# A change to a kernel

A Trainium2 kernel in raw Bass. Each change is traced through the code before it is run; then its result is given, and at the end why.

## The inputs

From the reference program:

~~~python
kernel_name = 'mk_seq_postln_d1_jaxref_r8_0a2040'
~~~

The reference program's inputs, by name, type and shape:

~~~text
L0_attn_x: float32 [8, 512, 128]
L0_attn_wq: float32 [128, 128]
L0_attn_w_down: float32 [128, 64]
L0_attn_wk_up: float32 [64, 128]
L0_attn_wv_up: float32 [64, 128]
L0_attn_wo: float32 [128, 128]
L0_ffn_norm_weight: float32 [128]
L0_ffn_router_w: float32 [8, 128]
L0_ffn_sw1: float32 [128, 512]
L0_ffn_sb1: float32 [512]
L0_ffn_sw2: float32 [512, 128]
L0_ffn_sb2: float32 [128]
L0_ffn_ew1: float32 [8, 128, 512]
L0_ffn_eb1: float32 [8, 512]
L0_ffn_ew2: float32 [8, 512, 128]
L0_ffn_eb2: float32 [8, 128]
~~~

## The kernel

This version passes the check below. Parts that the changes do not touch are left out, as marked.

~~~python
from contextlib import ExitStack
import numpy as np
import concourse.bass as bass
from concourse import mybir
F32 = mybir.dt.float32
BF16 = mybir.dt.bfloat16
F32R = mybir.dt.float32r
U32 = mybir.dt.uint32
ACT = mybir.ActivationFunctionType
ALU = mybir.AluOpType
AXIS_X = mybir.AxisListType.X
P = 128
N_HEAD = 16
PAGE = 32
ROPE_THETA = 10000.0
TOPK = 2
LN_EPS = 1e-5
RMS_EPS = 1e-8
TOPK_EPS = 1e-6
HALF = 64
PARTS = 3
TERMS = [(0, 0), (0, 1), (0, 2), (1, 0), (1, 1), (2, 0)]
MASK_BIG = -1.0e38
class Engine:
    def __init__(self, engine):
        self.engine, self.past = engine, {}
    def wait_ge(self, sem, value):
        if value > self.past.get(sem.name, 0):
            self.past[sem.name] = value
            self.engine.wait_ge(sem, value)
def due(starts, step, offset=0):
    return [b for b, first in starts.items() if first + offset == step]
def build(nc, x, xT_in, wq2, w_downT, wkv_up, wo, norm_weight, router_wT, sw1, sw2, sb2, b1T_in,
          ew1, ew2, eb2, rope_cos, rope_sin, stack_rows, identb_in, ident_in,
          before_in, prior_in, region_in, thresholds_in, upto_in, tile_index_in, token_in, out):
    B, T, E = x.shape
    L = w_downT.shape[0]
    D = E // N_HEAD
    NE, _, H = ew1.shape
    assert E == P and D == 8 and T == 512
    QT = T // P
    NT = B * QT
    HT = H // P
    NP = N_HEAD // 2
    GH = 4
    NG = N_HEAD // GH
    PPB = P // PAGE
    N_MASK = QT * (PPB - 1)
    ROWS_CONST = PARTS + N_MASK
    ROW_TERM = PARTS
    ROW_MASK = ROW_TERM + D * len(TERMS)
    DEPTH = ROW_MASK + N_MASK
    assert DEPTH <= HALF
    SCALE = 1.0 / float(np.sqrt(D))
    VW = 32
    PAIR = 2 * D
    SLOTS = 10
    LAG = 34
    NSTACK = 3
    FT = 2 * P
    ROWS = NT * P + FT
    N_TILES = NT * P * TOPK // FT + NE - 1
    MAX_E_TILES = NT * P // FT
    NPROB = 12
    N_SHARED = NT // 2
    ROW_W = E + 4
    GROUPS = B * NG
    PER_B = NG * SLOTS
    PER_H = PER_B // 2
    STEPS = GROUPS * SLOTS + LAG + 10
    PROJECT = {b: PER_B * b - 63 for b in range(B)}
    LOADS = {b: PER_B * b - 36 for b in range(B)}
    MAXIMA = {(b, half): PER_B * b + PER_H * (half + 1) for b in range(B) for half in range(2)}
    VALUES = {b: PER_B * b + 12 for b in range(B)}
    FINISH = {b: PER_B * (b + 2) for b in range(B)}
    SPLIT = {f: STEPS - 6 + 2 * f for f in range(NE + 1)}
    SHARED = {m: STEPS + 7 * m for m in range(N_SHARED)}
    PLAIN, COS, SWAPPED, SIN = (0, 12), (2, 14), (2, 15), (4, 17)
    ROPE, HIGH, REST1, MID, LOW, STORE = (5, 18), (8, 20), (10, 22), (11, 23), (12, 24), (14, 26)
    HEADS, SHARES_OF, ATTN_T, ATTN_T_OUT = (4, 6), (6, 8), 14, 16
    WO, ADD, STATS, AGGR, NORM, XN = 27, 29, (30, 32), 33, 34, 45
    XN_T, XN_T_OUT, XN_LO, ROUTER, GATE, TOKEN = 49, 51, 53, 64, 65, 43
    ABOVE, TIES, CHOOSE, RANK, PICK, SHARES, AHEAD, ROWS_OF, SCATTER = 75, 76, 77, 79, 81, 82, 83, 84, 85
    PLAN = FINISH[B - 1] + SCATTER
    LAST = SHARED[N_SHARED - 1] + 6
    spare = {}
    for step in range(PROJECT[0], LAST):
# ... lines 88 to 112 left out
    for step in range(PROJECT[0], LAST):
# ... lines 114 to 126 left out
    with ctx:
        def sb(name, shape, dt=F32, side="left"):
            return ctx.enter_context(nc.sbuf_tensor(name, shape, dt, side=side))
        def sem(name):
            return ctx.enter_context(nc.semaphore(name))
        psum = ctx.enter_context(nc.psum_tensor("psum", [P, 8, 512], F32))
        EXP_BANKS, MAX_BANKS, PV_BANK, MISC_BANKS = (0, 1, 2), (3, 4), 5, (6, 7)
        x_tok = sb("x_tok", [P, NT, E])
        ident = sb("ident", [P, P])
# ... lines 136 to 143 left out
        token = sb("token", [P, NT])
# ... lines 145 to 151 left out
        tile_index = sb("tile_index", [P, N_TILES, NE])
        row_of = sb("row_of", [P, TOPK, NT], U32)
        minus_half = sb("minus_half", [P, QT])
        before = sb("before", [P, NE, NE])
        W = H + HT * E
        Q_WORDS = K_WORDS = NP * T // 2
        S_WORDS = Q_WORDS + K_WORDS
        recycled = sb("recycled", [P, max(2 * S_WORDS, (NE + 1) * W)])
        w_sb = recycled[:, 0:(NE + 1) * W].rearrange("p (f w) -> p f w", w=W)
        FIRST_FFNS = S_WORDS // W
        xnT_hi = sb("xnT_hi", [P, NT, P], F32R)
        xnT_lo = sb("xnT_lo", [P, NT, P], F32R)
        outT = sb("outT", [P, 2, T])
        rsum = sb("rsum", [P, 2 * N_HEAD])
        attn = sb("attn", [P, QT, E])
        attnT = sb("attnT", [P, T])
        stats = sb("stats", [P, QT, 6])
        moments = sb("moments", [P, QT, 2])
        rstd = sb("rstd", [P, QT])
        rms = sb("rms", [P, QT])
        xn = [sb(f"xn{i}", [P, QT, ROW_W]) for i in range(2)]
        xnT = sb("xnT", [P, T])
        gate = sb("gate", [P, QT, NE])
        above = sb("above", [P, QT, NE, NE])
        equal = sb("equal", [P, QT, NE, NE])
        rank = sb("rank", [P, QT, NE])
        chosen = sb("chosen", [P, 2 * QT - 1, NE], BF16)
        row_all = sb("row_all", [P, QT, NE])
        picked = sb("picked", [P, 2 * TOPK, QT, NE])
        row_f = sb("row_f", [P, TOPK, QT])
        gsum = sb("gsum", [P, QT])
        share = sb("share", [P, TOPK, QT])
        att = ExitStack()
        def asb(name, shape, dt=F32):
            return att.enter_context(nc.sbuf_tensor(name, shape, dt))
# ... lines 187 to 193 left out
        V_BLOCK = GH * VW + PAIR
# ... lines 195 to 234 left out
        scr_qk = nc.dram_tensor("scr_qk", [B, 2, PARTS, P, T], BF16, kind="Internal").ap()
        xs_dram = nc.dram_tensor("xs_dram", [NE * ROWS + FT, ROW_W], F32, kind="Internal").ap()
        ys_dram = nc.dram_tensor("ys_dram", [TOPK * NT * P + 3 * FT, E], F32, kind="Internal").ap()
        scr_m = nc.dram_tensor("scr_m", [B, 2, PARTS * N_HEAD // 2, T], BF16, kind="Internal").ap()
# ... lines 239 to 254 left out
        s_pv, s_outT = sem("pv"), sem("outT")
        s_norm, s_mom, s_first = (sem(n) for n in ("norm", "mom", "first_k"))
        s_route, s_rows = sem("route"), sem("rows")
        s_scatter = [sem(f"scatter{i}") for i in range(2)]
        s_whi, s_wlo = sem("w_hi"), sem("w_lo")
        s_plan, s_table = sem("plan"), sem("table")
        s_regend, s_pad, s_padtile, s_token = sem("region_end"), sem("pad"), sem("pad_tile"), sem("token")
# ... lines 262 to 270 left out
        pe, act, dve, pool, sp = (Engine(e) for e in (nc.tensor, nc.scalar, nc.vector, nc.gpsimd, nc.sync))
        N_LATE = 16 * 16
        N_ROWS = 16 * 6
        def pool_did(*key):
            return s_pool, pooled[key] + 1
        def spare_bank(key):
            return psum[:, MISC_BANKS[spare[key] % 2], :]
        def full(key):
            return s_full[spare[key] % 2], spare[key] // 2 + 1
        def freed(key):
            return s_free[spare[key] % 2], spare[key] // 2 + 1
        def bank_before(key):
            return s_free[spare[key] % 2], spare[key] // 2
        def load_of(b):
            return 16 * 26 * (b // NSTACK + 1)
        def maxima_of(b, half):
            return 32 * (2 * (b // NSTACK) + half + 1)
        def probs_at(G, s):
            return (G * SLOTS + s) % NPROB
        PV_PIECES = [(0, 0, 2 * P), (0, 2 * P, T), (1, P, 5 * P // 2), (1, 5 * P // 2, T), (3, 3 * P, T), (2, 2 * P, T)]
        def pv_of_slot(G, s):
            return 6 * G + (2 if s < GH else 5 if s < 2 * GH else 6)
        def exp_plan(g, s):
            if s < GH:
                return [(g * GH + (s ^ 1), 0, 0)]
            if s < 2 * GH:
                return [(g * GH + (s - GH ^ 1), 1, 0), (g * GH + (s - GH ^ 1), 3, 3 * P)]
            return [(g * GH + (2 * GH + 1 - s) + 2 * i, 2, 2 * P * i) for i in range(2)]
        def max_plan(g, s):
            if s < GH:
                return [(g * GH + s, 3, 0)]
            if s < 2 * GH:
                return [(g * GH + s - GH, 2, 0), (g * GH + s - GH, 0, 3 * P)]
            return [(g * GH + (s - 2 * GH) + 2 * i, 1, 2 * P * i) for i in range(2)]
        def scores_at(step):
            return (*divmod(step - LAG, SLOTS), *divmod(step, SLOTS))
        pair_of = lambda m: slice(2 * m, 2 * m + 2)
        rows_of = lambda dram, first: dram[bass.ds(first, FT), :].rearrange("(j p) e -> p j e", p=P)
        def after_attention(engine):
            engine.wait_ge(*full(("rank", B - 1)))
            engine.wait_ge(*freed(("router", B - 1)))
            engine.wait_ge(s_rows, B)
            engine.wait_ge(*pool_did("xn_lo", B - 1))
            engine.wait_ge(s_outT, GROUPS // 2)
        def sync_program():
            dma = nc.sync.dma_start
            def load_xT(b):
                dma(xT[b % NSTACK][:, :], xT_in[b]).then_inc(s_xT[b % NSTACK], 16)
            def place_rows(i):
                bf = lambda s, first, n: (stack_rows[s, first:first + n, :].bitcast(BF16).unsqueeze(1)
                                          .broadcast_to([n, NP, T]))
                for hp in range(2):
                    r = HALF * hp
                    dma(k_stack[i][r:r + PARTS, :, :], bf(1, 0, PARTS)).then_inc(s_rows_in[i], 16)
                    dma(k_stack[i][r + ROW_MASK:r + DEPTH, :, :], bf(1, PARTS, N_MASK)).then_inc(s_rows_in[i], 16)
                    dma(q_stack[i][r + ROW_MASK:r + DEPTH, :, :], bf(0, PARTS, N_MASK)).then_inc(s_rows_in[i], 16)
# ... lines 327 to 342 left out
            def load_weights(ffns):
                for f in ffns:
                    w1, w2 = (sw1, sw2) if f == 0 else (ew1[f - 1], ew2[f - 1])
                    dma(w_sb[:, f, 0:H], w1).then_inc(s_weights, 16)
                    dma(w_sb[:, f, H:W].rearrange("p (t o) -> p t o", o=E),
                        w2.rearrange("(t p) o -> p t o", p=P)).then_inc(s_weights, 16)
# ... lines 349 to 357 left out
            for step in range(PROJECT[0], LAST):
# ... lines 359 to 373 left out
                for b in due(VALUES, step, 2):
                    if b + NSTACK < B:
                        sp.wait_ge(*full(("values", b)))
                        load_xT(b + NSTACK)
                if step == LOADS[0] + 1:
                    place_rows(1)
                    load_xT(2)
                if step == PER_H + 5:
                    dma(ident[:, :], ident_in).then_inc(s_late, 16)
                    for dst, src in ((wo_sb[:, :], wo), (nw_col[:, :], norm_weight.rearrange("(p a) -> p a", a=1)),
                                     (rwT_raw[:, :], router_wT), (b1T[:, :], b1T_in),
                                     (b2_rows[:, 0, :],
                                      sb2.rearrange("(a n) -> a n", a=1).broadcast_to([P, E])),
                                     (b2_rows[:, 1:, :], eb2.unsqueeze(0).broadcast_to([P, NE, E])),
                                     (token[:, :], token_in), (before[:, :, :], before_in),
                                     (prior[:, :], prior_in.bitcast(BF16)), (region[:, :], region_in),
                                     (thresholds[:, :, :], thresholds_in), (upto[:, :, :], upto_in),
                                     (tile_index[:, :, :], tile_index_in)):
# ... lines 392 to 398 left out
                if step == LAG + PER_B * (B - 2):
                    sp.wait_ge(s_exp_full, PER_B * (B - 2))
                    load_weights(range(FIRST_FFNS))
                    load_weights(range(2 * FIRST_FFNS, NE + 1))
                if step == LAG + PER_B * (B - 1):
                    sp.wait_ge(s_exp_full, PER_B * (B - 1))
                    load_weights(range(FIRST_FFNS, 2 * FIRST_FFNS))
            sp.wait_ge(s_padtile, 1)
            dma(rows_of(xs_dram, NE * ROWS), pad[:, :, :]).then_inc(s_pad, 16)
            sp.wait_ge(s_regend, 1)
            for e_ in range(NE):
                first = nc.sync.value_load(region_end[0:1, e_:e_ + 1], min_val=0, max_val=NE * ROWS - FT)
                dma(rows_of(xs_dram, first), pad[:, :, :]).then_inc(s_pad, 16)
            after_attention(sp)
            for u in range(N_TILES):
                sp.wait_ge(s_table, 1)
                row = nc.sync.value_load(table[0:1, 1, u:u + 1], min_val=0, max_val=NE * ROWS)
                sp.wait_ge(s_pad, 16 * (NE + 1))
                for i in range(2):
                    sp.wait_ge(s_scatter[i], 16 * TOPK * QT * (B // 2))
                sp.wait_ge(s_turn, u - 2)
                sp.wait_ge(s_meta, 5 * (u - 2))
                dma(x_in[u % 3][:, :, :], rows_of(xs_dram, row)).then_inc(s_xs[u % 3], 16)
            for r in range(3):
                sp.wait_ge(s_ys[r], 16 * 2 * len(range(r, N_TILES, 3)))
            sp.wait_ge(s_o, N_SHARED + N_TILES)
            sp.wait_ge(s_w2, N_TILES)
            sp.wait_ge(s_wlo, NE + 1)
            for b in range(B):
                for k in range(TOPK):
# ... lines 429 to 436 left out
        def tensor_program():
# ... lines 438 to 488 left out
            def hidden(n, w, xh, xl):
                for i in range(2):
                    bank = psum[:, (2 * n + i) % 4, :]
                    pe.wait_ge(s_g, 2 * (n - 2) + i + 1)
                    for c in range(2):
                        at = slice((2 * i + c) * P, (2 * i + c + 1) * P)
                        dst = bank[:, c * FT:(c + 1) * FT]
                        mm(dst, w[:, 0, at], xh, start=True, stop=False)
                        mm(dst, w[:, 0, at], xl, start=False, stop=False)
                        ins = mm(dst, w[:, 1, at], xh, start=False, stop=True)
                    ins.then_inc(s_hid, 1)
            def project_out(n, w2):
                bank = psum[:, 4 + n % 2, :]
                pe.wait_ge(s_g, 2 * n + 2)
                pe.wait_ge(s_y, n - 1)
                for j in range(2):
                    for t4 in range(HT):
                        ins = mm(bank[:, j * P:(j + 1) * P], g_f[n % 2][:, t4, j * P:(j + 1) * P], w2[:, t4, :],
                                 start=(t4 == 0), stop=(t4 == HT - 1))
                ins.then_inc(s_o, 1)
            for step in range(PROJECT[0], LAST):
# ... lines 510 to 573 left out
                for b in due(FINISH, step, WO):
                    key = ("wo", b)
                    pe.wait_ge(*bank_before(key))
                    pe.wait_ge(*freed(("attnT", b)))
                    for j in range(QT):
                        ins = mm(spare_bank(key)[:, j * P:(j + 1) * P], attnT[:, j * P:(j + 1) * P],
                                 wo_sb[:, :], start=True, stop=True)
                    ins.then_inc(full(key)[0], 1)
                for b in due(FINISH, step, XN_T):
                    key = ("xnT", b)
                    pe.wait_ge(*bank_before(key))
                    pe.wait_ge(*pool_did("xn", b))
                    for j in range(QT):
                        ins = turn(spare_bank(key)[:, j * P:(j + 1) * P], xn[b % 2][:, j, 0:E], ident[:, :])
                    ins.then_inc(full(key)[0], 1)
                for b in due(FINISH, step, ROUTER):
                    key = ("router", b)
                    pe.wait_ge(*bank_before(key))
                    pe.wait_ge(s_setup, 1)
                    pe.wait_ge(*freed(("xnT", b)))
                    for j in range(QT):
                        ins = mm(spare_bank(key)[:, j * NE:(j + 1) * NE], xnT[:, j * P:(j + 1) * P],
                                 rwT[:, :], start=True, stop=True)
                    ins.then_inc(full(key)[0], 1)
                for b in due(FINISH, step, RANK):
                    key = ("rank", b)
# ... lines 600 to 635 left out
        def scalar_program():
            activate = nc.scalar.activation
            def relu(n, bias):
                for t4 in range(HT):
                    k, c = divmod(t4, 2)
                    act.wait_ge(s_hid, 2 * n + k + 1)
                    act.wait_ge(s_o, n - 1)
                    ins = activate(g_f[n % 2][:, t4, :], psum[:, (2 * n + k) % 4, c * FT:(c + 1) * FT],
                                   ACT.Relu, bias=bias(t4))
                    if c == 1:
                        ins.then_inc(s_g, 1)
            for step in range(PROJECT[0], LAST):
# ... lines 648 to 683 left out
                for b in due(FINISH, step, ATTN_T_OUT):
                    act.wait_ge(*full(("attnT", b)))
                    if b >= 1:
                        act.wait_ge(*full(("wo", b - 1)))
                    activate(attnT[:, :], spare_bank(("attnT", b)), ACT.Copy).then_inc(freed(("attnT", b))[0], 1)
                for b in due(FINISH, step, XN_T_OUT):
                    act.wait_ge(*full(("xnT", b)))
                    if b >= 1:
                        act.wait_ge(*pool_did("xn_lo", b - 1))
                    activate(xnT[:, :], spare_bank(("xnT", b)), ACT.Copy)
                    activate(xnT_hi[:, b * QT:(b + 1) * QT, :].rearrange("p q t -> p (q t)"),
                             spare_bank(("xnT", b)), ACT.Copy).then_inc(freed(("xnT", b))[0], 1)
                for b in due(FINISH, step, TOKEN):
                    act.wait_ge(s_late, N_LATE)
                    act.wait_ge(s_scatter[b % 2], 16 * TOPK * QT * (b // 2))
                    activate(xn[b % 2][:, :, E + 1], token[:, b * QT:(b + 1) * QT], ACT.Copy).then_inc(s_token, 1)
                for b in due(FINISH, step, GATE):
                    act.wait_ge(*full(("router", b)))
                    activate(gate[:, :, :].rearrange("p q n -> p (q n)"),
                             spare_bank(("router", b))[:, 0:QT * NE], ACT.Exp, scale=-1.0
                             ).then_inc(freed(("router", b))[0], 1)
                for f in due(SPLIT, step):
                    act.wait_ge(s_weights, 16 * 2 * (NE + 1))
# ... lines 707 to 710 left out
                    for s_ in range(2):
                        act.wait_ge(s_store[s_], 16 * B)
                    activate(w1_split[:, f, 0, :], w_sb[:, f, 0:H], ACT.Copy, scale=nw_col[:, 0:1]).then_inc(s_whi, 1)
                for m in due(SHARED, step, 1):
                    relu(m, lambda t4: b1T[:, t4:t4 + 1])
# ... lines 716 to 731 left out
        def vector_program():
# ... lines 733 to 766 left out
            for step in range(PROJECT[0], LAST):
# ... lines 768 to 826 left out
                if step == PROJECT[0] + ROPE[1]:
                    dve.wait_ge(*freed(("plain", 0, 1)))
                    dve.wait_ge(*freed(("swapped", 0, 1)))
                    v.tensor_tensor(turned[1][:, :], turned[1][:, :], raw[1][:, :], ALU.add).then_inc(s_first, 1)
                if step == PROJECT[0] + REST1[1]:
                    dve.wait_ge(s_high, 2)
                    v.tensor_tensor(raw[1][:, :], turned[1][:, :], parts[1][:, 0, :], ALU.subtract).then_inc(s_first, 1)
                    dve.wait_ge(s_first, 2)
                    v.tensor_copy(parts[1][:, 1, :], raw[1][:, :]).then_inc(s_first, 1)
                    dve.wait_ge(s_first, 3)
                    v.tensor_tensor(parts[1][:, 2, :], raw[1][:, :], parts[1][:, 1, :], ALU.subtract
                                    ).then_inc(s_first, 1)
                for c in range(2):
                    for b in due(FINISH, step, SHARES_OF[c]):
                        key = ("heads", b, c)
                        heads = spare_bank(key).rearrange("p (h c) -> p h c", c=PAIR)
                        dve.wait_ge(*full(key))
                        if c or b:
                            dve.wait_ge(*freed(("heads", b, 0) if c else ("heads", b - 1, 1)))
                        v.reciprocal(rsum[:, :], heads[:, :, D]).then_inc(s_norm, 1)
                        dve.wait_ge(s_norm, 2 * b + c + 1)
                        if b:
                            dve.wait_ge(*full(("attnT", b - 1)))
                        v.tensor_tensor(attn[:, 2 * c:2 * c + 2, :].rearrange("p j (h d) -> p (j h) d", d=D),
                                        heads[:, :, 0:D], rsum[:, :].unsqueeze(2).broadcast_to([P, 2 * N_HEAD, D]),
                                        ALU.mult).then_inc(freed(key)[0], 1)
                for b in due(FINISH, step, ADD):
                    rows = x_tok[:, b * QT:(b + 1) * QT, :]
                    dve.wait_ge(*full(("wo", b)))
                    v.tensor_tensor(rows, spare_bank(("wo", b)).rearrange("p (q e) -> p q e", q=QT), rows, ALU.add
                                    ).then_inc(freed(("wo", b))[0], 1)
                for k in range(2):
                    for b in due(FINISH, step, STATS[k]):
                        dve.wait_ge(*freed(("wo", b)))
                        if b:
                            dve.wait_ge(*pool_did("norm", b - 1, 5 + QT))
                        for j in (2 * k, 2 * k + 1):
                            v.bn_stats(stats[:, j, :], x_tok[:, b * QT + j, :]).then_inc(s_mom, 1)
                for b in due(FINISH, step, AGGR):
                    dve.wait_ge(s_mom, 2 * QT * b + QT)
                    for j in range(QT):
                        v.bn_aggr(moments[:, j, :], stats[:, j, :]).then_inc(s_mom, 1)
                for b in due(FINISH, step, ABOVE):
                    mine = gate[:, :, :].unsqueeze(3).broadcast_to([P, QT, NE, NE])
                    other = gate[:, :, :].unsqueeze(2).broadcast_to([P, QT, NE, NE])
                    dve.wait_ge(*freed(("router", b)))
                    v.tensor_scalar(gate[:, :, :], gate[:, :, :], 1.0, None, ALU.add).then_inc(s_route, 1)
                    dve.wait_ge(s_route, 19 * b + 1)
                    v.reciprocal(gate[:, :, :], gate[:, :, :]).then_inc(s_route, 1)
                    dve.wait_ge(s_route, 19 * b + 2)
                    v.tensor_tensor(above[:, :, :, :], other, mine, ALU.is_gt).then_inc(s_route, 1)
                    v.tensor_tensor(equal[:, :, :, :], other, mine, ALU.is_equal).then_inc(s_route, 1)
                for b in due(FINISH, step, TIES):
                    earlier = before[:, :, :].unsqueeze(1).broadcast_to([P, QT, NE, NE])
                    dve.wait_ge(s_route, 19 * b + 4)
                    v.tensor_tensor(equal[:, :, :, :], equal[:, :, :, :], earlier, ALU.mult).then_inc(s_route, 1)
                    dve.wait_ge(s_route, 19 * b + 5)
                    v.tensor_tensor(above[:, :, :, :], above[:, :, :, :], equal[:, :, :, :], ALU.add
                                    ).then_inc(s_route, 1)
                for b in due(FINISH, step, CHOOSE):
                    dve.wait_ge(s_route, 19 * b + 6)
                    v.tensor_reduce(rank[:, :, :], above[:, :, :, :], AXIS_X, ALU.add).then_inc(s_route, 1)
                    dve.wait_ge(s_route, 19 * b + 7)
                    v.tensor_scalar(chosen[:, QT - 1:, :], rank[:, :, :], float(TOPK), None, ALU.is_lt
                                    ).then_inc(s_route, 1)
                for b in due(FINISH, step, PICK):
                    tiles = slice(b * QT, (b + 1) * QT)
                    dve.wait_ge(s_route, 19 * b + 7)
                    for k in range(TOPK):
                        v.scalar_tensor_tensor(out=picked[:, k, :, :], in0=rank[:, :, :], scalar=float(k),
                                               in1=gate[:, :, :], op0=ALU.is_equal, op1=ALU.mult
                                               ).then_inc(s_route, 1)
                    dve.wait_ge(s_route, 19 * b + 10)
                    v.tensor_reduce(share[:, :, :], picked[:, 0:TOPK, :, :], AXIS_X, ALU.add
                                    ).then_inc(s_route, 1)
                for b in due(FINISH, step, SHARES):
                    dve.wait_ge(s_route, 19 * b + 11)
                    v.tensor_tensor(gsum[:, :], share[:, 0, :], share[:, 1, :], ALU.add).then_inc(s_route, 1)
                    dve.wait_ge(s_route, 19 * b + 12)
                    v.tensor_scalar(gsum[:, :], gsum[:, :], TOPK_EPS, None, ALU.add).then_inc(s_route, 1)
                    dve.wait_ge(s_route, 19 * b + 13)
                    v.reciprocal(gsum[:, :], gsum[:, :]).then_inc(s_route, 1)
                    dve.wait_ge(s_route, 19 * b + 14)
                    v.tensor_tensor(share[:, :, :], share[:, :, :],
                                    gsum[:, :].unsqueeze(1).broadcast_to([P, TOPK, QT]), ALU.mult
                                    ).then_inc(s_route, 1)
                for b in due(FINISH, step, AHEAD):
                    bank = spare_bank(("rank", b))
                    ahead = bank[:, 0:QT * NE].rearrange("p (q n) -> p q n", n=NE)
                    dve.wait_ge(*full(("rank", b)))
                    dve.wait_ge(s_setup, 1)
                    if b:
                        dve.wait_ge(*freed(("rank", b - 1)))
                    v.tensor_tensor(row_all[:, :, :], ahead, filled[:, :].unsqueeze(1).broadcast_to([P, QT, NE]),
                                    ALU.add).then_inc(s_route, 1)
                    dve.wait_ge(s_route, 19 * b + 16)
                    v.tensor_tensor(filled[:, :], bank[:, P:P + NE], filled[:, :], ALU.add
                                    ).then_inc(freed(("rank", b))[0], 1)
                for b in due(FINISH, step, ROWS_OF):
                    tiles = slice(b * QT, (b + 1) * QT)
                    dve.wait_ge(s_route, 19 * b + 16)
                    for k in range(TOPK):
                        v.scalar_tensor_tensor(out=picked[:, TOPK + k, :, :], in0=rank[:, :, :], scalar=float(k),
                                               in1=row_all[:, :, :], op0=ALU.is_equal, op1=ALU.mult
                                               ).then_inc(s_route, 1)
                    dve.wait_ge(s_route, 19 * b + 18)
                    v.tensor_reduce(row_f[:, :, :], picked[:, TOPK:, :, :], AXIS_X, ALU.add).then_inc(s_route, 1)
                    dve.wait_ge(s_route, 19 * b + 19)
                    v.tensor_copy(row_of[:, :, tiles], row_f[:, :, :])
                    v.tensor_copy(xn[b % 2][:, :, E], row_f[:, 0, :])
                    v.tensor_copy(xn[b % 2][:, :, E + 2], share[:, 0, :])
                    v.tensor_tensor(xn[b % 2][:, :, E + 3], share[:, 1, :], share[:, 0, :], ALU.subtract
                                    ).then_inc(s_rows, 1)
                for f in due(SPLIT, step, 1):
                    dve.wait_ge(s_whi, f + 1)
# ... lines 942 to 944 left out
                for m in due(SHARED, step, 4):
                    dve.wait_ge(s_o, m + 1)
                    dve.wait_ge(*pool_did("xn", m // 2))
                    v.tensor_tensor(x_tok[:, pair_of(m), :],
                                    psum[:, 4 + m % 2, 0:FT].rearrange("p (j e) -> p j e", j=2),
                                    x_tok[:, pair_of(m), :], ALU.add).then_inc(s_y, 1)
                if step == PLAN:
                    plan_tiles()
# ... lines 953 to 1029 left out
        def gpsimd_program():
# ... lines 1031 to 1038 left out
            for step in range(PROJECT[0], LAST):
# ... lines 1040 to 1065 left out
                for b in due(FINISH, step, NORM):
# ... lines 1067 to 1074 left out
                    for j in range(QT):
                        pool.wait_ge(s_pool, pooled["norm", b, 2 + j])
                        g.tensor_scalar(x_tok[:, b * QT + j, :], x_tok[:, b * QT + j, :], moments[:, j, 0:1],
                                        rstd[:, j:j + 1], ALU.subtract, ALU.mult).then_inc(s_pool, 1)
                    pool.wait_ge(s_pool, pooled["norm", b, 2 + QT])
                    g.tensor_tensor(rms[:, :], rstd[:, :], rstd[:, :], ALU.mult).then_inc(s_pool, 1)
                    pool.wait_ge(s_pool, pooled["norm", b, 3 + QT])
                    g.tensor_tensor(rms[:, :], rms[:, :], var, ALU.mult).then_inc(s_pool, 1)
                    pool.wait_ge(s_pool, pooled["norm", b, 4 + QT])
                    g.tensor_scalar(rms[:, :], rms[:, :], RMS_EPS, None, ALU.add).then_inc(s_pool, 1)
                    pool.wait_ge(s_pool, pooled["norm", b, 5 + QT])
                    g.tensor_tensor(rms[:, :], rms[:, :], minus_half[:, :], ALU.pow).then_inc(s_pool, 1)
                for b in due(FINISH, step, XN):
                    pool.wait_ge(s_pool, pooled["xn", b])
                    pool.wait_ge(s_scatter[b % 2], 16 * TOPK * QT * (b // 2))
                    g.tensor_tensor(xn[b % 2][:, :, 0:E], x_tok[:, b * QT:(b + 1) * QT, :],
                                    rms[:, :].unsqueeze(2).broadcast_to([P, QT, E]), ALU.mult).then_inc(s_pool, 1)
                for b in due(FINISH, step, XN_LO):
                    flat = lambda a: a[:, b * QT:(b + 1) * QT, :].rearrange("p q t -> p (q t)")
                    pool.wait_ge(s_pool, pooled["xn_lo", b])
                    pool.wait_ge(*freed(("xnT", b)))
                    g.tensor_tensor(flat(xnT_lo), xnT[:, :], flat(xnT_hi).bitcast(F32), ALU.subtract
                                    ).then_inc(s_pool, 1)
                for n in range(TOPK * QT):
                    for b in due(FINISH, step, SCATTER + 2 * n):
                        j, k = divmod(n, TOPK)
                        pool.wait_ge(s_rows, b + 1)
                        pool.wait_ge(s_token, b + 1)
                        g.indirect_dma_start(
                            xs_dram, bass.IndirectOffsetOnAxis(row_of[:, k, b * QT + j:b * QT + j + 1], 0),
                            xn[b % 2][:, j, :], None).then_inc(s_scatter[b % 2], 16)
            for u in range(N_TILES):
                pool.wait_ge(s_ready, u + 1)
                pool.wait_ge(s_meta, 5 * u + 5)
                for j in range(2):
                    g.indirect_dma_start(ys_dram, bass.IndirectOffsetOnAxis(y_row[u % 3][:, j:j + 1], 0),
                                         y_out[u % 3][:, j, :], None).then_inc(s_ys[u % 3], 16)
                if u < B:
                    pool.wait_ge(s_pool, len(pooled))
                    pool.wait_ge(s_bias, u)
                    pool.wait_ge(s_y, N_SHARED)
                    g.tensor_tensor(x_tok[:, u * QT:(u + 1) * QT, :], x_tok[:, u * QT:(u + 1) * QT, :],
                                    b2_rows[:, 0:1, :].broadcast_to([P, QT, E]), ALU.add).then_inc(s_bias, 1)
            for b in range(B):
                of_b = slice(b * QT, (b + 1) * QT)
# ... lines 1120 to 1130 left out
_INS = ["L0_attn_x", "L0_attn_xT", "L0_attn_wq2", "L0_attn_w_downT", "L0_attn_wkv_up", "L0_attn_wo",
        "L0_ffn_norm_weight", "L0_ffn_router_wT", "L0_ffn_sw1", "L0_ffn_sw2", "L0_ffn_sb2", "L0_ffn_b1T",
        "L0_ffn_ew1", "L0_ffn_ew2", "L0_ffn_eb2"]
def columns(E):
    pair, half, d = np.meshgrid(np.arange(N_HEAD // 2), np.arange(2), np.arange(E // N_HEAD), indexing="ij")
    return (pair * 2 * (E // N_HEAD) + half * (E // N_HEAD) + d).transpose(1, 2, 0).ravel()
def laid_out(inputs):
    x, wq, wk, wo = (inputs[f"L0_attn_{n}"] for n in ("x", "wq", "wk_up", "wo"))
    E = x.shape[2]
# ... lines 1140 to 1151 left out
def shape_constants(T, E, n_expert, n_token):
    D = E // N_HEAD
# ... lines 1154 to 1159 left out
    rope_cos = np.ascontiguousarray(cos[:, pair].T)
    rope_sin = np.ascontiguousarray((sin[:, pair] * sign).T)
# ... lines 1162 to 1169 left out
    stack_rows = bf16(np.stack([np.concatenate([np.zeros((PARTS, T)), mask_q]),
                                np.concatenate([-np.ones((PARTS, T)), mask_k])]))
    e = np.arange(n_expert)
    n_rows = n_token + 2 * P
    wide = lambda a: np.ascontiguousarray(np.broadcast_to(a.astype(np.float32), (P,) + a.shape))
    prior = bf16(np.triu(np.ones((P, P)), 1))
    n_tiles = n_token * TOPK // (2 * P) + n_expert - 1
    thresholds = np.broadcast_to(2 * P * np.arange(n_token // (2 * P)), (n_expert, n_token // (2 * P)))
    tile_index = np.broadcast_to(np.arange(n_tiles)[:, None], (n_tiles, n_expert))
    return [rope_cos, rope_sin, stack_rows, bf16(np.eye(P)), np.eye(P, dtype=np.float32), wide(e[None, :] < e[:, None]),
            prior, wide(e * n_rows), wide(thresholds), wide(e[None, :] <= e[:, None]), wide(tile_index),
            np.arange(n_token, dtype=np.float32).reshape(-1, P).T]
def kernel(**inputs):
    import numpy as _np
    import concourse.bacc as _bacc
    from concourse import mybir as _mybir
    from concourse.bass_utils import run_bass_kernel_spmd as _run
    nc = _bacc.Bacc("TRN2", target_bir_lowering=False, num_devices=1)
    arrays, args = {}, []
    def give(name, a):
        a = _np.ascontiguousarray(a)
        arrays[name] = a
        args.append(nc.dram_tensor(name, a.shape, _mybir.dt.from_np(a.dtype), kind="ExternalInput").ap())
    given = laid_out(inputs)
    for name in _INS:
        give(f"in_{name}", given[name])
    B, T, E = inputs["L0_attn_x"].shape
    for i, a in enumerate(shape_constants(T, E, inputs["L0_ffn_ew1"].shape[0], B * T)):
        give(f"const_{i}", a)
    args.append(nc.dram_tensor("out", (B, T, E), F32, kind="ExternalOutput").ap())
    build(nc, *args)
    r = _run(nc, [arrays], core_ids=[0])
    return r.results[0]["out"]
~~~

## The check

Each version is built for the chip and then run in the instruction-level simulator with its race detector on. The run must end, and the outputs must be finite and agree with the reference within bounds. A version can fail by a data race, a semaphore race, a deadlock, NaN or inf, wrong values, a read of memory that it has not written, or a refusal by the build. The simulator fills memory that was never written with NaN and refuses most reads of bytes that still belong to an earlier tile.

## Change 1, to the kernel above

~~~diff
--- before.py
+++ after.py
@@ -29,7 +29,8 @@
             self.past[sem.name] = value
             self.engine.wait_ge(sem, value)
 def due(starts, step, offset=0):
-    return [b for b, first in starts.items() if first + offset == step]
+    of = lambda b: offset if isinstance(offset, int) else offset[max(0, b + 3 - len(starts))]
+    return [b for b, first in starts.items() if first + of(b) == step]
 def build(nc, x, xT_in, wq2, w_downT, wkv_up, wo, norm_weight, router_wT, sw1, sw2, sb2, b1T_in,
           ew1, ew2, eb2, rope_cos, rope_sin, stack_rows, identb_in, ident_in,
           before_in, prior_in, region_in, thresholds_in, upto_in, tile_index_in, token_in, out):
@@ -69,19 +70,25 @@
     PER_H = PER_B // 2
     STEPS = GROUPS * SLOTS + LAG + 10
     PROJECT = {b: PER_B * b - 63 for b in range(B)}
-    LOADS = {b: PER_B * b - 36 for b in range(B)}
+    LOADS = {b: PER_B * b - 32 for b in range(B)}
     MAXIMA = {(b, half): PER_B * b + PER_H * (half + 1) for b in range(B) for half in range(2)}
     VALUES = {b: PER_B * b + 12 for b in range(B)}
     FINISH = {b: PER_B * (b + 2) for b in range(B)}
     SPLIT = {f: STEPS - 6 + 2 * f for f in range(NE + 1)}
     SHARED = {m: STEPS + 7 * m for m in range(N_SHARED)}
     PLAIN, COS, SWAPPED, SIN = (0, 12), (2, 14), (2, 15), (4, 17)
-    ROPE, HIGH, REST1, MID, LOW, STORE = (5, 18), (8, 20), (10, 22), (11, 23), (12, 24), (14, 26)
-    HEADS, SHARES_OF, ATTN_T, ATTN_T_OUT = (4, 6), (6, 8), 14, 16
-    WO, ADD, STATS, AGGR, NORM, XN = 27, 29, (30, 32), 33, 34, 45
-    XN_T, XN_T_OUT, XN_LO, ROUTER, GATE, TOKEN = 49, 51, 53, 64, 65, 43
-    ABOVE, TIES, CHOOSE, RANK, PICK, SHARES, AHEAD, ROWS_OF, SCATTER = 75, 76, 77, 79, 81, 82, 83, 84, 85
-    PLAN = FINISH[B - 1] + SCATTER
+    ROPE, HIGH, REST1, MID, LOW, STORE = (5, 19), (8, 23), (10, 25), (11, 26), (12, 27), (14, 29)
+    HEADS, SHARES_OF = ((4, 4, 0), (6, 6, 1)), (8, 8, 2)
+    ATTN_T, ATTN_T_OUT, WO, ADD = (14, 14, 5), (16, 16, 6), (24, 24, 12), (26, 26, 13)
+    STATS, AGGR, NORM, XN = ((27, 27, 14), (28, 28, 14)), (30, 30, 15), (46, 46, 16), (55, 55, 17)
+    XN_T, XN_T_OUT, XN_LO = (66, 66, 40), (68, 68, 41), (98, 90, 43)
+    ROUTER, GATE, TOKEN = (76, 76, 47), (77, 77, 48), (73, 73, 45)
+    SIGMOID, ABOVE, EQUAL = ((83, 78, 49), (84, 78, 49)), (85, 79, 50), (86, 79, 50)
+    TIES, SUM, ORDER, CHOOSE = (87, 80, 51), (89, 80, 51), (90, 81, 52), (91, 81, 52)
+    PICK, SHARES, RANK = ((92, 82, 53), (93, 82, 53)), ((94, 83, 54), (95, 83, 54)), (96, 83, 61)
+    AHEAD, ROWS_OF, ROW, META = (98, 85, 62), ((102, 86, 63), (103, 86, 63)), (104, 87, 64), (105, 87, 64)
+    SCATTER = [(106 + 2 * n, 88 + 2 * n, 65 + 2 * n) for n in range(TOPK * QT)]
+    PLAN = FINISH[B - 1] + META[2] + 1
     LAST = SHARED[N_SHARED - 1] + 6
     spare = {}
     for step in range(PROJECT[0], LAST):
@@ -152,7 +159,7 @@
         tile_index = sb("tile_index", [P, N_TILES, NE])
         row_of = sb("row_of", [P, TOPK, NT], U32)
         minus_half = sb("minus_half", [P, QT])
-        before = sb("before", [P, NE, NE])
+        before = sb("before", [P, NE, NE], BF16)
         W = H + HT * E
         Q_WORDS = K_WORDS = NP * T // 2
         S_WORDS = Q_WORDS + K_WORDS
@@ -162,7 +169,7 @@
         xnT_hi = sb("xnT_hi", [P, NT, P], F32R)
         xnT_lo = sb("xnT_lo", [P, NT, P], F32R)
         outT = sb("outT", [P, 2, T])
-        rsum = sb("rsum", [P, 2 * N_HEAD])
+        rsum = sb("rsum", [P, 2, 2 * N_HEAD])
         attn = sb("attn", [P, QT, E])
         attnT = sb("attnT", [P, T])
         stats = sb("stats", [P, QT, 6])
@@ -172,8 +179,8 @@
         xn = [sb(f"xn{i}", [P, QT, ROW_W]) for i in range(2)]
         xnT = sb("xnT", [P, T])
         gate = sb("gate", [P, QT, NE])
-        above = sb("above", [P, QT, NE, NE])
-        equal = sb("equal", [P, QT, NE, NE])
+        above = sb("above", [P, QT, NE, NE], BF16)
+        equal = sb("equal", [P, QT, NE, NE], BF16)
         rank = sb("rank", [P, QT, NE])
         chosen = sb("chosen", [P, 2 * QT - 1, NE], BF16)
         row_all = sb("row_all", [P, QT, NE])
@@ -385,7 +392,7 @@
                                      (b2_rows[:, 0, :],
                                       sb2.rearrange("(a n) -> a n", a=1).broadcast_to([P, E])),
                                      (b2_rows[:, 1:, :], eb2.unsqueeze(0).broadcast_to([P, NE, E])),
-                                     (token[:, :], token_in), (before[:, :, :], before_in),
+                                     (token[:, :], token_in), (before[:, :, :], before_in.bitcast(BF16)),
                                      (prior[:, :], prior_in.bitcast(BF16)), (region[:, :], region_in),
                                      (thresholds[:, :, :], thresholds_in), (upto[:, :, :], upto_in),
                                      (tile_index[:, :, :], tile_index_in)):
@@ -836,20 +843,22 @@
                     dve.wait_ge(s_first, 3)
                     v.tensor_tensor(parts[1][:, 2, :], raw[1][:, :], parts[1][:, 1, :], ALU.subtract
                                     ).then_inc(s_first, 1)
-                for c in range(2):
-                    for b in due(FINISH, step, SHARES_OF[c]):
-                        key = ("heads", b, c)
-                        heads = spare_bank(key).rearrange("p (h c) -> p h c", c=PAIR)
-                        dve.wait_ge(*full(key))
-                        if c or b:
-                            dve.wait_ge(*freed(("heads", b, 0) if c else ("heads", b - 1, 1)))
-                        v.reciprocal(rsum[:, :], heads[:, :, D]).then_inc(s_norm, 1)
-                        dve.wait_ge(s_norm, 2 * b + c + 1)
-                        if b:
-                            dve.wait_ge(*full(("attnT", b - 1)))
+                for b in due(FINISH, step, SHARES_OF):
+                    both = psum[:, MISC_BANKS[0]:MISC_BANKS[1] + 1, :].rearrange("p i (h c) -> p i h c", c=PAIR)
+                    for c in range(2):
+                        dve.wait_ge(*full(("heads", b, c)))
+                    if b:
+                        dve.wait_ge(*freed(("heads", b - 1, 1)))
+                    v.reciprocal(rsum[:, :, :], both[:, :, :, D]).then_inc(s_norm, 1)
+                    dve.wait_ge(s_norm, b + 1)
+                    if b:
+                        dve.wait_ge(*full(("attnT", b - 1)))
+                    for c in range(2):
+                        i = spare["heads", b, c] % 2
                         v.tensor_tensor(attn[:, 2 * c:2 * c + 2, :].rearrange("p j (h d) -> p (j h) d", d=D),
-                                        heads[:, :, 0:D], rsum[:, :].unsqueeze(2).broadcast_to([P, 2 * N_HEAD, D]),
-                                        ALU.mult).then_inc(freed(key)[0], 1)
+                                        both[:, i, :, 0:D],
+                                        rsum[:, i, :].unsqueeze(2).broadcast_to([P, 2 * N_HEAD, D]),
+                                        ALU.mult).then_inc(freed(("heads", b, c))[0], 1)
                 for b in due(FINISH, step, ADD):
                     rows = x_tok[:, b * QT:(b + 1) * QT, :]
                     dve.wait_ge(*full(("wo", b)))
@@ -866,42 +875,48 @@
                     dve.wait_ge(s_mom, 2 * QT * b + QT)
                     for j in range(QT):
                         v.bn_aggr(moments[:, j, :], stats[:, j, :]).then_inc(s_mom, 1)
-                for b in due(FINISH, step, ABOVE):
-                    mine = gate[:, :, :].unsqueeze(3).broadcast_to([P, QT, NE, NE])
-                    other = gate[:, :, :].unsqueeze(2).broadcast_to([P, QT, NE, NE])
+                of_pairs = lambda a, axis: a.unsqueeze(axis).broadcast_to([P, QT, NE, NE])
+                mine, other = of_pairs(gate[:, :, :], 3), of_pairs(gate[:, :, :], 2)
+                for b in due(FINISH, step, SIGMOID[0]):
                     dve.wait_ge(*freed(("router", b)))
                     v.tensor_scalar(gate[:, :, :], gate[:, :, :], 1.0, None, ALU.add).then_inc(s_route, 1)
+                for b in due(FINISH, step, SIGMOID[1]):
                     dve.wait_ge(s_route, 19 * b + 1)
                     v.reciprocal(gate[:, :, :], gate[:, :, :]).then_inc(s_route, 1)
+                for b in due(FINISH, step, ABOVE):
                     dve.wait_ge(s_route, 19 * b + 2)
                     v.tensor_tensor(above[:, :, :, :], other, mine, ALU.is_gt).then_inc(s_route, 1)
+                for b in due(FINISH, step, EQUAL):
+                    dve.wait_ge(s_route, 19 * b + 2)
                     v.tensor_tensor(equal[:, :, :, :], other, mine, ALU.is_equal).then_inc(s_route, 1)
                 for b in due(FINISH, step, TIES):
                     earlier = before[:, :, :].unsqueeze(1).broadcast_to([P, QT, NE, NE])
                     dve.wait_ge(s_route, 19 * b + 4)
                     v.tensor_tensor(equal[:, :, :, :], equal[:, :, :, :], earlier, ALU.mult).then_inc(s_route, 1)
+                for b in due(FINISH, step, SUM):
                     dve.wait_ge(s_route, 19 * b + 5)
                     v.tensor_tensor(above[:, :, :, :], above[:, :, :, :], equal[:, :, :, :], ALU.add
                                     ).then_inc(s_route, 1)
-                for b in due(FINISH, step, CHOOSE):
+                for b in due(FINISH, step, ORDER):
                     dve.wait_ge(s_route, 19 * b + 6)
                     v.tensor_reduce(rank[:, :, :], above[:, :, :, :], AXIS_X, ALU.add).then_inc(s_route, 1)
+                for b in due(FINISH, step, CHOOSE):
                     dve.wait_ge(s_route, 19 * b + 7)
                     v.tensor_scalar(chosen[:, QT - 1:, :], rank[:, :, :], float(TOPK), None, ALU.is_lt
                                     ).then_inc(s_route, 1)
-                for b in due(FINISH, step, PICK):
-                    tiles = slice(b * QT, (b + 1) * QT)
-                    dve.wait_ge(s_route, 19 * b + 7)
-                    for k in range(TOPK):
+                for k in range(TOPK):
+                    for b in due(FINISH, step, PICK[k]):
+                        dve.wait_ge(s_route, 19 * b + 7)
                         v.scalar_tensor_tensor(out=picked[:, k, :, :], in0=rank[:, :, :], scalar=float(k),
                                                in1=gate[:, :, :], op0=ALU.is_equal, op1=ALU.mult
                                                ).then_inc(s_route, 1)
+                for b in due(FINISH, step, SHARES[0]):
                     dve.wait_ge(s_route, 19 * b + 10)
                     v.tensor_reduce(share[:, :, :], picked[:, 0:TOPK, :, :], AXIS_X, ALU.add
                                     ).then_inc(s_route, 1)
-                for b in due(FINISH, step, SHARES):
                     dve.wait_ge(s_route, 19 * b + 11)
                     v.tensor_tensor(gsum[:, :], share[:, 0, :], share[:, 1, :], ALU.add).then_inc(s_route, 1)
+                for b in due(FINISH, step, SHARES[1]):
                     dve.wait_ge(s_route, 19 * b + 12)
                     v.tensor_scalar(gsum[:, :], gsum[:, :], TOPK_EPS, None, ALU.add).then_inc(s_route, 1)
                     dve.wait_ge(s_route, 19 * b + 13)
@@ -922,17 +937,18 @@
                     dve.wait_ge(s_route, 19 * b + 16)
                     v.tensor_tensor(filled[:, :], bank[:, P:P + NE], filled[:, :], ALU.add
                                     ).then_inc(freed(("rank", b))[0], 1)
-                for b in due(FINISH, step, ROWS_OF):
-                    tiles = slice(b * QT, (b + 1) * QT)
-                    dve.wait_ge(s_route, 19 * b + 16)
-                    for k in range(TOPK):
+                for k in range(TOPK):
+                    for b in due(FINISH, step, ROWS_OF[k]):
+                        dve.wait_ge(s_route, 19 * b + 16)
                         v.scalar_tensor_tensor(out=picked[:, TOPK + k, :, :], in0=rank[:, :, :], scalar=float(k),
                                                in1=row_all[:, :, :], op0=ALU.is_equal, op1=ALU.mult
                                                ).then_inc(s_route, 1)
+                for b in due(FINISH, step, ROW):
                     dve.wait_ge(s_route, 19 * b + 18)
                     v.tensor_reduce(row_f[:, :, :], picked[:, TOPK:, :, :], AXIS_X, ALU.add).then_inc(s_route, 1)
+                for b in due(FINISH, step, META):
                     dve.wait_ge(s_route, 19 * b + 19)
-                    v.tensor_copy(row_of[:, :, tiles], row_f[:, :, :])
+                    v.tensor_copy(row_of[:, :, b * QT:(b + 1) * QT], row_f[:, :, :])
                     v.tensor_copy(xn[b % 2][:, :, E], row_f[:, 0, :])
                     v.tensor_copy(xn[b % 2][:, :, E + 2], share[:, 0, :])
                     v.tensor_tensor(xn[b % 2][:, :, E + 3], share[:, 1, :], share[:, 0, :], ALU.subtract
@@ -1096,7 +1112,7 @@
                     g.tensor_tensor(flat(xnT_lo), xnT[:, :], flat(xnT_hi).bitcast(F32), ALU.subtract
                                     ).then_inc(s_pool, 1)
                 for n in range(TOPK * QT):
-                    for b in due(FINISH, step, SCATTER + 2 * n):
+                    for b in due(FINISH, step, SCATTER[n]):
                         j, k = divmod(n, TOPK)
                         pool.wait_ge(s_rows, b + 1)
                         pool.wait_ge(s_token, b + 1)
@@ -1176,7 +1192,7 @@
     n_tiles = n_token * TOPK // (2 * P) + n_expert - 1
     thresholds = np.broadcast_to(2 * P * np.arange(n_token // (2 * P)), (n_expert, n_token // (2 * P)))
     tile_index = np.broadcast_to(np.arange(n_tiles)[:, None], (n_tiles, n_expert))
-    return [rope_cos, rope_sin, stack_rows, bf16(np.eye(P)), np.eye(P, dtype=np.float32), wide(e[None, :] < e[:, None]),
+    return [rope_cos, rope_sin, stack_rows, bf16(np.eye(P)), np.eye(P, dtype=np.float32), bf16(wide(e[None, :] < e[:, None])),
             prior, wide(e * n_rows), wide(thresholds), wide(e[None, :] <= e[:, None]), wide(tile_index),
             np.arange(n_token, dtype=np.float32).reshape(-1, P).T]
 def kernel(**inputs):
~~~

### Trace

1. The hunks in order.
 - `due` accepts a tuple offset, indexed by `max(0, b + 3 - len(starts))`.
 - `LOADS` moves from -36 to -32. The ROPE to STORE offsets move, and nearly every `FINISH` offset becomes a triple. `SCATTER` becomes a list of triples, and `PLAN` follows `META[2]`.
 - `before`, `above` and `equal` become BF16. `rsum` becomes [P, 2, 32].
 - The DMA of `before` bitcasts its source.
 - `SHARES_OF` becomes one block that reads both MISC banks (6 and 7), with one `s_norm` increment per batch.
 - The routing blocks on VectorE are split (SIGMOID, EQUAL, SUM, ORDER, PICK[k], SHARES[0/1], ROWS_OF[k], ROW, META). `s_route` still serves them.
 - The scatter loop on GpSimd uses `SCATTER[n]`.
 - The `before` constant goes through `bf16(...)`.

2. `due`. For `FINISH`, len is B. Batch B-1 gives index 2, B-2 gives index 1, and B-3 and below give index 0. Integer offsets keep the old value, so `PROJECT`, `VALUES`, `SPLIT` and `SHARED` are unaffected. Numbers: `NG = 16 // 4 = 4`, `PER_B = 4 * 10 = 40`, `FINISH[b] = 40 * (b + 2)`. With F = FINISH[B-1], FINISH[B-2] = F - 40 and FINISH[B-3] = F - 80. The batch count is at least 3, since `load_xT(2)` reads `xT_in[2]` unconditionally.

3. `rsum` and the pair of heads banks. Does `both` read two banks that really hold the two heads keys? `spare["heads", b, 0]` and `spare["heads", b, 1]` must differ in parity. The heads steps are 4 and 6 modulo 40. Apart from the last batch, the other visible users, modulo 40, are values 12, attnT 14, rank 16 (3 for batch B-2), wo 24, xnT 26, router 36, and the projections from 17 on (17, 19, 29, 32). None falls on 4, 5 or 6. For the last batch the steps are F and F + 1, with none of those keys between. The numbering code is left out, but by step order the two are consecutive. The reciprocal waits `full` of both keys and neither is freed until its multiply, so no other writer is admitted. `dve.wait_ge(s_norm, b + 1)` matches one increment per batch. This closes.

4. `s_route` counts per batch: SIGMOID 2, ABOVE 1, EQUAL 1, TIES 1, SUM 1, ORDER 1, CHOOSE 1, PICK 2, then the `share` reduction 1, `gsum` add 1, add of epsilon 1, reciprocal 1, multiply 1. That makes 15. AHEAD adds 1 and ROWS_OF 2, giving 18, and ROW gives 19. Do the thresholds still mean the same instructions? For indices 0, 1 and 2 the steps rise as 83..105, 78..87 and 49..64, and inside one step the code order holds. Batches must not interleave: batch b ends at 105, and batch b+1 begins at 40 + 83 = 123. B-3 ends at F + 25 and B-2 begins at F + 38. B-2 ends at F + 47 and B-1 begins at F + 49. The counts hold.

5. BF16 mask tiles. `above` and `equal` hold 0 or 1 and their sum is 0 or 1, all exact in bf16. `before` is written under its own name by the late DMA before TIES. The host packing in `bf16` is left out, and `prior` uses the same bitcast form. All operands are in SBUF on VectorE, which accepts 16-bit data. Nothing wrong shows.

6. `xnT`. ScalarE writes it at 68 after `pool_did("xn_lo", b - 1)`. For b = B-1 that is F + 41, and GpSimd issues xn_lo of B-2 at F - 40 + 90 = F + 50. Can this hold in a circle? Before F + 50 GpSimd needs s_rows of B-2 (VectorE at F + 47) and s_token of B-2 (ScalarE at F + 33). ScalarE held at F + 41 blocks neither. VectorE's first need for ScalarE's batch B-1 gate is SIGMOID at F + 49. On this part alone there is no cycle.

7. The gate tile at the end. GATE of B-1 (F + 48) overwrites `gate`, which PICK of B-2 reads at F + 42. The ordering runs through router of B-1, issued behind rank of B-2 on TensorE, whose wait lines are left out. This place stays open, and matters only if execution gets there.

8. The two `xn` buffers and the scatter. GpSimd runs:
 `pool.wait_ge(s_scatter[b % 2], 16 * TOPK * QT * (b // 2))`
 before writing `xn[b % 2][:, :, 0:E]`. Each of the 8 scatters of a batch adds 16, so one batch adds 128. For batch b the wait demands every earlier batch of the same parity, b-2 included.
 Steady trip, b = 2 when it has index 0: XN is at 160 + 55 = 215. Batch 0 scatters at 80 + 106 = 186 through 80 + 120 = 200, earlier in the GpSimd program. That closes.
 Batch B-2, index 1: XN is at F - 40 + 55 = F + 15. Batch B-4, if present, scatters from F - 120 + 106 = F - 14 through F. That closes too.

9. Last trip, b = B-1, index 2. XN is at F + 17. Which step scatters batch B-3? Its index is max(0, B-3+3-B) = 0, so `SCATTER[n][0] = 106 + 2n`. The steps are F - 80 + 106 = F + 26 through F + 40. Both blocks are in the same GpSimd step loop, so the XN wait of step F + 17 stands in the stream ahead of all eight scatters of B-3.

10. Could the wait be dropped or already met? `Engine.wait_ge` drops it only if a value at least as large was already waited for. Earlier waits by GpSimd on this semaphore ask at most 128 * ((B-3) // 2), and this one asks 128 * ((B-1) // 2), larger by 128, so it is emitted. Only the eight indirect DMAs of each batch of that parity increment `s_scatter`. At F + 17 they have supplied 128 * ((B-3) // 2). The missing 128 come from B-3's scatters, issued by the same engine after this wait. The Trainium skill's DMA page says a semaphore wait happens on the issuing sequencer before dispatch, so the later scatter cannot pass it. For B = 4: b = 3, F = 200, XN at step 217 waits `s_scatter[1] >= 128`, and batch 1 scatters at 120 + 106 = 226 through 240. The semaphore stands at 0.

11. Before the change the same trip was XN at F + 45 and scatter of B-3 at F - 80 + 85 = F + 5 through F + 19, so the order was right. The new triple reverses it for the last batch only.

12. What is reached first? GpSimd stops at F + 17 with `xn` of B-1 unwritten. TensorE then waits for `pool_did("xn", B - 1)` at F + 40, so the gate overwrite of step 7 never runs. The stall does not depend on timing. A race in left-out lines before this point remains possible but nothing printed shows one. The forecast is a hang in which GpSimd waits on its own later scatters.

Verdict before the run: it deadlocks (chance of passing: 3 in 100).

### Result

The version deadlocked.

~~~text
DeadlockException: Deadlock detected!
simulate(): machine quiescent with 21 timeline(s) still parked — deadlock:
  core 0 I-12573: parked on SemWait { wait: SyncWait { sync_type: semaphore, id: 144, ant_name: Some("scatter1"), wait_mode: sem_ge_imm, wait_value: Some(384), wait_reg: None }, receive_overhead_ns: 35 }
  core 0 I-4338: parked on SemWait { wait: SyncWait { sync_type: semaphore, id: 166, ant_name: Some("g"), wait_mode: sem_ge_imm, wait_value: Some(10), wait_reg: None }, receive_overhead_ns: 12 }
  core 0 I-483: parked on SemWait { wait: SyncWait { sync_type: semaphore, id: 149, ant_name: Some("region_end"), wait_mode: sem_ge_imm, wait_value: Some(1), wait_reg: None }, receive_overhead_ns: 0 }
  core 0 I-6669: parked on SemWait { wait: SyncWait { sync_type: semaphore, id: 118, ant_name: Some("pool_done"), wait_mode: sem_ge_imm, wait_value: Some(159), wait_reg: None }, receive_overhead_ns: 8 }
  core 0 I-9852: parked on SemWait { wait: SyncWait { sync_type: semaphore, id: 167, ant_name: Some("o"), wait_mode: sem_ge_imm, wait_value: Some(5), wait_reg: None }, receive_overhead_ns: 7 }
[cut]
~~~

## Trying a fix

Step 9 found this fault. `scatter1` at 384 is `16 * TOPK * QT * (b // 2)` with b = 7, so B = 8: `XN` at F + 17 precedes the scatters of batch 5 at F + 26 to F + 40. Step 6 missed a like slip: `XN_LO` of B-1 at F + 43 precedes that of B-2 at F + 50.

~~~diff
--- before.py
+++ after.py
@@ -81,6 +81,6 @@
     HEADS, SHARES_OF = ((4, 4, 0), (6, 6, 1)), (8, 8, 2)
     ATTN_T, ATTN_T_OUT, WO, ADD = (14, 14, 5), (16, 16, 6), (24, 24, 12), (26, 26, 13)
-    STATS, AGGR, NORM, XN = ((27, 27, 14), (28, 28, 14)), (30, 30, 15), (46, 46, 16), (55, 55, 17)
-    XN_T, XN_T_OUT, XN_LO = (66, 66, 40), (68, 68, 41), (98, 90, 43)
+    STATS, AGGR, NORM, XN = ((27, 27, 14), (28, 28, 14)), (30, 30, 15), (46, 46, 16), (55, 55, 41)
+    XN_T, XN_T_OUT, XN_LO = (66, 66, 40), (68, 68, 41), (98, 80, 43)
     ROUTER, GATE, TOKEN = (76, 76, 47), (77, 77, 48), (73, 73, 45)
     SIGMOID, ABOVE, EQUAL = ((83, 78, 49), (84, 78, 49)), (85, 79, 50), (86, 79, 50)
@@ -707,4 +707,6 @@
                 for b in due(FINISH, step, GATE):
                     act.wait_ge(*full(("router", b)))
+                    if b >= 1:
+                        act.wait_ge(s_route, 19 * b - 9)
                     activate(gate[:, :, :].rearrange("p q n -> p (q n)"),
                              spare_bank(("router", b))[:, 0:QT * NE], ACT.Exp, scale=-1.0
~~~

`XN` of B-1 now follows the last scatter of B-3, and `XN_LO` of B-2 at F + 40 precedes both ScalarE's wait for it at F + 41 and `XN_LO` of B-1. The new `s_route` wait orders `GATE` of B-1 after `PICK` of B-2 at F + 42, the place step 7 left open. TensorE waits at F + 40 for GpSimd at F + 41, without a circle. The risk is that left-out code numbers `pooled` otherwise, or a later race. Chance of passing: 80 in 100.

The patched version passed the check.

The run confirms that the three edits together remove the hang; it was in the simulator, not on a chip. The fault is cured: `XN` of the last batch moves 24 steps later, giving up most of its early start and placing it after `XN_T` at F + 40 in step order. The `XN_LO` edit and the `s_route` wait were not tested alone. The first rests on the left-out numbering of `pooled`, the second on the left-out `RANK` waits.

## Why change 1 failed

The deciding rule comes from the code and the Trainium skill's DMA page: the wait happens on the issuing sequencer before dispatch, so a scatter later in the same stream cannot pass it. Before the change all batches had equal offsets, so batch B-3's scatters always stood ahead of `XN` of B-1. A chip would hang too (not run).

The trace in hindsight. The forecast was right. Steps 9 and 10 decided it. Step 12 is false in "TensorE then waits for `pool_did("xn", B - 1)` at F + 40": the message shows `g >= 10`, which is `project_out` of n = 4, likely held because ScalarE stopped at F + 28 and never ran the relu of F + 33. Step 6 is false in "On this part alone there is no cycle", if `pooled` is numbered in step order: it leaves out `XN_LO` of B-1 at F + 43, which waits for ScalarE's F + 41 ahead of `XN_LO` of B-2 at F + 50; the failing run ended before that place. Step 7 rested on left-out TensorE lines, so whether change 1 alone had that fault stays open; the patched version adds `act.wait_ge(s_route, 19 * b - 9)` there. Step 3 relied on the left-out numbering of `spare`.

To carry over. When a schedule gives the last batches shorter offsets, compare each buffer-reuse wait of a short batch with the release steps of the older, long-offset batch on the same engine. If the wait needs a release that stands later in its own stream, the kernel deadlocks. Follow such waits through other engines too: `XN_LO` of B-1 waits for ScalarE, which waits for a later `XN_LO` on GpSimd.
